# A change to a kernel

A Trainium2 kernel in raw Bass. Each change is traced through the code before it is run; then its result is given, and at the end why.

## The inputs

The reference program's inputs, by name, type and shape:

~~~text
x: float32 [16, 128, 256]
ctx_2048: float32 [16, 128, 256]
g_xattn: float32 [1]
g_ffn: float32 [1]
L0_xattn_gamma: float32 []
L0_ffn_gate_w: float32 [256, 768]
L0_ffn_up_w: float32 [256, 768]
L0_ffn_down_w: float32 [768, 256]
L0_ffn_gate_scale: float32 [768]
L0_ffn_up_scale: float32 [768]
L0_ffn_down_scale: float32 [256]
~~~

## The kernel

This version passes the check below.

~~~python
import concourse.bass as bass
from concourse import mybir
from contextlib import ExitStack
NB = 16
D = 128
L = 256
NH = 8
DH = D // NH
P = 128
LT = L // P
NG = 4
PAR = 2
FILLS = LT * NG
LEAD = 14
ASIDE = (LEAD + 2) % 4
RING = 7
TAIL = 3
ROWS = 4
SLOTW = 32
CH = 4
NCH = NB // CH
TOK = CH * P
I = 768
IT = I // P
HT = L // P
WD = 2
EPS = 1e-5
E4M3_MIN_EXP = 2.0 ** -6
E4M3_MAGIC = 1.5 * 2.0 ** 20
HALF = HT * I // 2
HALF_BINADES = (1, 2, 4, 5, 6, 8)
HALF_ROUNDED = (2, 3, 5, 6, 7, 8)
def fill_banks():
    total = NB * FILLS
    order = [("s", n) for n in range(LEAD)]
    for n in range(total):
        if n + LEAD < total:
            order.append(("s", n + LEAD))
        order.append(("t", n))
    table, held = {}, {}
    for at, (kind, n) in enumerate(order):
        bank = TAIL + n % 3 if kind == "t" and n + LEAD >= total else at % RING
        table[kind, n] = bank, held.get(bank)
        held[bank] = kind, n
    return table, held
def build(nc, x, ctx, g_xattn, g_ffn, gamma, gate_w, up_w, down_w, gate_scale, up_scale, down_scale, out):
    f32, f32r, bf16, f16, u32 = (mybir.dt.float32, mybir.dt.float32r, mybir.dt.bfloat16,
                                 mybir.dt.float16, mybir.dt.uint32)
    ALU = mybir.AluOpType
    ACT = mybir.ActivationFunctionType
    AX = mybir.AxisListType
    es = ExitStack()
    with es:
        def sb(name, shape, dt=f32):
            return es.enter_context(nc.sbuf_tensor(name, shape, dt))
        def sem(name):
            return es.enter_context(nc.semaphore(name))
        def sems(name, n):
            return [sem(f"{name}{j}") for j in range(n)]
        u_scr = nc.dram_tensor("u_scr", (NB, NH, SLOTW, L), f32, kind="Internal").ap()
        r_scr = nc.dram_tensor("r_scr", (NB, NH, L), f32, kind="Internal").ap()
        ident = sb("ident", [P, P])
        ident_b = sb("ident_b", [P, P], bf16)
        ones_b = sb("ones_b", [P, P], bf16)
        mask = sb("mask", [P, PAR])
        pick = sb("pick", [P, PAR])
        sel = sb("sel", [P, PAR, P], bf16)
        mhalf = sb("mhalf", [P, CH])
        x_sb = sb("x_sb", [P, NB, L])
        c_sb = sb("c_sb", [P, NB, L])
        km = sb("km", [P, 2, PAR, L])
        qn = sb("qn", [P, 2, L])
        qm = sb("qm", [P, 4, PAR, L])
        neg_max = sb("neg_max", [P, 2, FILLS * PAR, 2])
        nm_parts = sb("nm_parts", [P, LT, P], bf16)
        max_t = sb("max_t", [P, 2, L], bf16)
        p_t = sb("p_t", [P, 2, FILLS, PAR * L])
        v_t = sb("v_t", [P, 3, LT, NH, SLOTW])
        u_sb = sb("u_sb", [P, 2, PAR, L])
        u_n = sb("u_n", [P, 2, CH, L])
        r_n = sb("r_n", [P, 2, CH, L])
        s_sp = sb("s_sp", [P, 2, CH * NH * L // P])
        r_sp = sb("r_sp", [P, 2, CH * NH * L // P])
        r_inv = sb("r_inv", [P, 2, CH * NH * L // P])
        stats = sb("stats", [P, NB, 6])
        mv = sb("mv", [P, NB, 2])
        veps = sb("veps", [P, NB])
        rstd = sb("rstd", [P, NB])
        stats2 = sb("stats2", [P, NB, 6])
        mv2 = sb("mv2", [P, NB, 2])
        veps2 = sb("veps2", [P, NB])
        rstd2 = sb("rstd2", [P, NB])
        neg_m2 = sb("neg_m2", [P, NB])
        shift2 = sb("shift2", [P, NB])
        xn2 = sb("xn2", [P, CH, L])
        gates = sb("gates", [P, 3])
        tanhs = sb("tanhs", [P, 2])
        c_att = sb("c_att", [P, 1])
        gs = sb("gs", [P, IT])
        us = sb("us", [P, IT])
        gs_half = sb("gs_half", [P, IT])
        gus = sb("gus", [P, IT])
        ds_row = sb("ds_row", [P, L])
        w_all = sb("w_all", [P, 3, HT * I])
        w_exp = sb("w_exp", [P, 3, HT * I])
        w_gu = sb("w_gu", [P, 2, HT * I], f16)
        wg, wu = (w_gu[:, m].rearrange("p (t n) -> p t n", t=HT) for m in range(2))
        wd = sb("wd", [P, IT, L], f32r)
        f_hi = sb("f_hi", [P, IT, TOK], f32r)
        f_lo = sb("f_lo", [P, IT, TOK], f32r)
        x_t = w_exp[:].rearrange("p m n -> p (m n)")[:, 0:NCH * HT * TOK].bitcast(f16).rearrange(
            "p (c a t n) -> p c a t n", c=NCH, a=2, t=HT)
        th, ga, fu = (sb(name, [P, 2, TOK]) for name in ("th", "ga", "fu"))
        yo, o_sb = (p_t[:, 1, CH * m:CH * (m + 1), :].rearrange("p (s a) n -> p s (a n)", s=2) for m in range(2))
        ps = es.enter_context(nc.psum_tensor("ps", [P, 8, 512], f32))
        PS_U = PS_M = 7
        PS_T, PS_Y = 4, 6
        PS_T0 = 0
        fill_bank, last_fill = fill_banks()
        def gate_bank(n, m):
            return (2, 6)[m] if n == 0 else (0 if n % 2 else 2) + m
        GROUPS = ((0, 1), (1, 4), (4, 8), (8, 12), (12, 16))
        def group_of(b):
            return [n for n, (lo, hi) in enumerate(GROUPS) if lo <= b < hi][0]
        x_in = sems("x_in", len(GROUPS))
        c_in = sems("c_in", len(GROUPS))
        gates_in = sem("gates_in")
        scales_in = sem("scales_in")
        w_in = sems("w_in", 3)
        consts = sem("consts")
        masks_ok = sem("masks_ok")
        sel_ok = sem("sel_ok")
        tanh_ok = sem("tanh_ok")
        coef_ok = sem("coef_ok")
        st1_ok = sem("st1_ok")
        ag1_ok = sem("ag1_ok")
        v1_ok = sem("v1_ok")
        r1_ok = sem("r1_ok")
        qn_ok = sem("qn_ok")
        qm_ok = sem("qm_ok")
        k_ok = sem("k_ok")
        s_ok = sem("s_ok")
        max_ok = sem("max_ok")
        mx_hi = sem("mx_hi")
        mx_ok = sem("mx_ok")
        m_ok = sem("m_ok")
        mt_sb = sem("mt_sb")
        vt_sb = sem("vt_sb")
        st_ok = sem("st_ok")
        exp_ok = sem("exp_ok")
        pv_ok = sem("pv_ok")
        u_ok = sem("u_ok")
        u_out = sems("u_out", 4)
        sum_in = sems("sum_in", 2)
        inv_ok = sem("inv_ok")
        rec_ok = sem("rec_ok")
        rec_out = sems("rec_out", 2)
        un_in = sems("un_in", 2)
        rn_in = sems("rn_in", 2)
        att_ok = sem("att_ok")
        x1_ok = sem("x1_ok")
        w_and = sem("w_and")
        w_exp_ok = sem("w_exp_ok")
        w_sum = sem("w_sum")
        w_ok = sem("w_ok")
        st2_ok = sem("st2_ok")
        ag2_ok = sem("ag2_ok")
        v2_ok = sem("v2_ok")
        r2_ok = sem("r2_ok")
        sh2_ok = sem("sh2_ok")
        n2_ok = sem("n2_ok")
        t_ok = sem("t_ok")
        hi_ok = sem("hi_ok")
        lo_ok = sem("lo_ok")
        gu_ok = sem("gu_ok")
        th_ok = sem("th_ok")
        ga_ok = sem("ga_ok")
        fu_ok = sem("fu_ok")
        fh_ok = sem("fh_ok")
        fl_ok = sem("fl_ok")
        fl_last = sem("fl_last")
        y_ok = sem("y_ok")
        yo_ok = sem("yo_ok")
        o_ok = sem("o_ok")
        last_ok = sem("last_ok")
        out_ok = sem("out_ok")
        block = es.enter_context(nc.Block())
        @block.sync
        def _(sp):
            def load(src, dst, done, n):
                lo, hi = GROUPS[n]
                sp.dma_start(dst[:, lo:hi, :], src[lo:hi].rearrange("b p l -> p b l")).then_inc(done[n], 16)
            for n in range(2):
                load(x, x_sb, x_in, n)
                load(ctx, c_sb, c_in, n)
            for j, src in enumerate((g_xattn, g_ffn, gamma)):
                sp.dma_start(gates[:, j:j + 1], src.rearrange("(a c) -> a c", c=1).broadcast_to([P, 1])
                             ).then_inc(gates_in, 16)
            for n in range(2, len(GROUPS)):
                load(x, x_sb, x_in, n)
                load(ctx, c_sb, c_in, n)
            for m, w in enumerate((gate_w, up_w, down_w)):
                src = w.rearrange("(t p) n -> p t n", p=P)
                sp.dma_start(w_all[:, m].rearrange("p (t n) -> p t n", t=src.shape[1]), src).then_inc(w_in[m], 16)
            for dst, src in ((gs, gate_scale), (us, up_scale)):
                sp.dma_start(dst[:], src.rearrange("(t p) -> p t", p=P),
                             allow_slow_non_contiguous=True).then_inc(scales_in, 16)
            sp.dma_start(ds_row[:], down_scale.rearrange("(a c) -> a c", a=1).broadcast_to([P, L])
                         ).then_inc(scales_in, 16)
            def save_u(b):
                sp.wait_ge(u_ok, b + 1)
                for e in range(PAR):
                    dst = u_scr[b].rearrange("(g e) r q -> g e r q", e=PAR)[:, e]
                    sp.dma_start(dst, u_sb[:, b % 2, e, :]
                                 ).then_inc(u_out[b % 4], 16)
            def load_sums(c):
                for b in range(CH * c, CH * (c + 1)):
                    sp.wait_ge(u_out[b % 4], 32 * (b // 4 + 1))
                if c >= 2:
                    sp.wait_ge(inv_ok, c - 1)
                sp.dma_start(s_sp[:, c % 2, :], u_scr[CH * c:CH * (c + 1), :, 0, :].rearrange("b h q -> (b h) q")
                             ).then_inc(sum_in[c % 2], 16)
            def load_heads(c):
                if c >= 2:
                    sp.wait_ge(x1_ok, c - 1)
                for j in range(CH):
                    sp.dma_start(u_n[:, c % 2, j, :], u_scr[CH * c + j, :, 1:1 + DH, :]).then_inc(un_in[c % 2], 16)
            def save_reciprocals(c):
                sp.wait_ge(rec_ok, c + 1)
                sp.dma_start(r_scr[CH * c:CH * (c + 1)].rearrange("b h q -> (b h) q"), r_sp[:, c % 2, :]
                             ).then_inc(rec_out[c % 2], 16)
            def load_reciprocals(c):
                sp.wait_ge(rec_out[c % 2], 16 * (c // 2 + 1))
                for j in range(CH):
                    src = r_scr[CH * c + j].rearrange("h (a q) -> h a q", a=1).broadcast_to([NH, DH, L])
                    sp.dma_start(r_n[:, c % 2, j, :], src).then_inc(rn_in[c % 2], 16)
            for b in range(NB):
                save_u(b)
                c, k = divmod(b, CH)
                if k == 3:
                    load_sums(c)
                    load_heads(c)
                if k == 1 and c > 0:
                    save_reciprocals(c - 1)
                    load_reciprocals(c - 1)
            save_reciprocals(NCH - 1)
            load_reciprocals(NCH - 1)
            def store(c):
                if c < NCH - 2:
                    sp.wait_ge(o_ok, c + 1)
                for q in range(CH):
                    if c >= NCH - 2:
                        sp.wait_ge(last_ok, 1 if c < NCH - 1 else 2 + q // 2)
                    sp.dma_start(out[CH * c + q], o_sb[:, c % 2, L * q:L * (q + 1)]).then_inc(out_ok, 16)
            for c in range(NCH):
                store(c)
            sp.wait_ge(out_ok, 16 * NB)
        @block.gpsimd
        def _(pool):
            nc.gpsimd.memset(ident[:], 0.0).then_inc(consts, 1)
            pool.wait_ge(consts, 1)
            nc.gpsimd.affine_select(out=ident[:], in_=ident[:], compare_op=ALU.not_equal, fill=1.0, base=0,
                                    pattern=[[-1, P]], channel_multiplier=1).then_inc(consts, 1)
            nc.gpsimd.memset(mhalf[:], -0.5).then_inc(consts, 1)
            nc.gpsimd.memset(ones_b[:], 1.0).then_inc(consts, 1)
            pool.wait_ge(consts, 4)
            nc.gpsimd.tensor_copy(ident_b[:], ident[:]).then_inc(consts, 1)
            def pow_group(n):
                lo, hi = GROUPS[n]
                pool.wait_ge(ag1_ok, hi)
                nc.gpsimd.tensor_scalar(veps[:, lo:hi], mv[:, lo:hi, 1], EPS, None, ALU.add).then_inc(v1_ok, 1)
                pool.wait_ge(v1_ok, n + 1)
                nc.gpsimd.tensor_tensor(rstd[:, lo:hi], veps[:, lo:hi], mhalf[:, 0:hi - lo], ALU.pow).then_inc(r1_ok, 1)
            def keys(b):
                pool.wait_ge(masks_ok, 1)
                pool.wait_ge(c_in[group_of(b)], 16)
                if b >= 2:
                    pool.wait_ge(s_ok, FILLS * (b - 1))
                for e in range(PAR):
                    nc.gpsimd.tensor_scalar(km[:, b % 2, e, :], c_sb[:, b, :], mask[:, e:e + 1], 1.0,
                                            ALU.mult, ALU.mult).then_inc(k_ok, 1)
            def queries(b):
                pool.wait_ge(r1_ok, group_of(b) + 1)
                if b >= 2:
                    pool.wait_ge(s_ok, FILLS * (b - 1))
                nc.gpsimd.tensor_scalar(qn[:, b % 2, :], x_sb[:, b, :], mv[:, b, 0:1], rstd[:, b:b + 1],
                                        ALU.subtract, ALU.mult).then_inc(qn_ok, 1)
                if b >= 4:
                    pool.wait_ge(st_ok, FILLS * (b - 3))
                pool.wait_ge(qn_ok, b + 1)
                for e in range(PAR):
                    nc.gpsimd.tensor_scalar(qm[:, b % 4, e, :], qn[:, b % 2, :], mask[:, e:e + 1], 1.0,
                                            ALU.mult, ALU.mult).then_inc(qm_ok, 1)
            keys(0)
            pow_group(0)
            queries(0)
            keys(1)
            pow_group(1)
            queries(1)
            nc.gpsimd.memset(nm_parts[:], 0.0).then_inc(consts, 1)
            nc.gpsimd.memset(v_t[:].rearrange("p s t h c -> p (s t h c)"), 0.0).then_inc(consts, 1)
            pool.wait_ge(consts, 7)
            nc.gpsimd.memset(v_t[:].rearrange("p s t h c -> p (s t h) c")[:, :, 0:1], 1.0).then_inc(consts, 1)
            def rounded(k):
                m, part = k // 2, slice(HALF * (k % 2), HALF * (k % 2 + 1))
                raw, exp = w_all[:, m, part], w_exp[:, m, part]
                to = wd[:].rearrange("p t n -> p (t n)")[:, part] if m == WD else w_gu[:, m, part]
                pool.wait_ge(w_exp_ok, k + 1)
                nc.gpsimd.tensor_tensor(raw, raw, exp, ALU.add).then_inc(w_sum, 1)
                pool.wait_ge(w_sum, k + 1)
                nc.gpsimd.tensor_tensor(to, raw, exp, ALU.subtract).then_inc(w_ok, 1)
            def attention(c):
                pool.wait_ge(un_in[c % 2], 16 * CH * (c // 2 + 1))
                pool.wait_ge(rn_in[c % 2], 16 * CH * (c // 2 + 1))
                u, r = (a[:, c % 2].rearrange("p h l -> p (h l)") for a in (u_n, r_n))
                nc.gpsimd.tensor_tensor(u, u, r, ALU.mult).then_inc(att_ok, 1)
                pool.wait_ge(att_ok, c + 1)
                x1 = x_sb[:, CH * c:CH * (c + 1), :].rearrange("p h l -> p (h l)")
                nc.gpsimd.tensor_tensor(x1, u, x1, ALU.add).then_inc(x1_ok, 1)
            def rstd_chunk(c):
                pool.wait_ge(ag2_ok, CH * (c + 1))
                at = slice(CH * c, CH * (c + 1))
                nc.gpsimd.tensor_scalar(neg_m2[:, at], mv2[:, at, 0], -1.0, None, ALU.mult)
                nc.gpsimd.tensor_scalar(veps2[:, at], mv2[:, at, 1], EPS, None, ALU.add).then_inc(v2_ok, 1)
                pool.wait_ge(v2_ok, c + 1)
                nc.gpsimd.tensor_tensor(rstd2[:, at], veps2[:, at], mhalf[:], ALU.pow).then_inc(r2_ok, 1)
                pool.wait_ge(r2_ok, c + 1)
                nc.gpsimd.tensor_tensor(shift2[:, at], neg_m2[:, at], rstd2[:, at], ALU.mult).then_inc(sh2_ok, 1)
            def norm_apply_first():
                for t in range(CH):
                    q = t
                    nc.gpsimd.tensor_scalar(xn2[:, q, :], x_sb[:, t, :], mv2[:, t, 0:1], rstd2[:, t:t + 1],
                                            ALU.subtract, ALU.mult).then_inc(n2_ok, 1)
            for b in range(NB):
                if b + 2 < NB:
                    if b + 2 in (2, 4, 8, 12) and group_of(b + 2) > 1:
                        pow_group(group_of(b + 2))
                    keys(b + 2)
                    queries(b + 2)
                if b in HALF_ROUNDED:
                    rounded(HALF_ROUNDED.index(b))
                if b == 9:
                    attention(0)
                if b == 12:
                    rstd_chunk(0)
                    norm_apply_first()
                if b == 13:
                    attention(1)
            rstd_chunk(1)
            attention(2)
            def result(c):
                pool.wait_ge(yo_ok, c + 1)
                x1 = x_sb[:, CH * c:CH * (c + 1), :].rearrange("p h l -> p (h l)")
                nc.gpsimd.tensor_tensor(o_sb[:, c % 2, :], yo[:, c % 2, :], x1, ALU.add).then_inc(o_ok, 1)
            for c in range(NCH):
                for it in range(IT):
                    if c == NCH - 1 and it == IT - 1:
                        break
                    n = IT * c + it
                    pool.wait_ge(fh_ok, n + 1)
                    nc.gpsimd.tensor_tensor(f_lo[:, it, :], fu[:, it % 2, :], f_hi[:, it, :].bitcast(f32),
                                            ALU.subtract).then_inc(fl_ok, 1)
                    if c == 0 and it == 4:
                        rstd_chunk(2)
                    if c == 1 and it == 2:
                        attention(3)
                    if c == 2 and it == 0:
                        rstd_chunk(3)
                    if it == 4 and 0 < c < NCH - 1:
                        result(c - 1)
        @block.scalar
        def _(act):
            act.wait_ge(gates_in, 48)
            nc.scalar.activation(tanhs[:], gates[:, 0:2], ACT.Tanh).then_inc(tanh_ok, 1)
            def max_out(b):
                act.wait_ge(m_ok, b + 1)
                if b >= 2:
                    act.wait_ge(st_ok, FILLS * (b - 1))
                nc.scalar.copy(max_t[:, b % 2, :], ps[:, PS_M, 0:L]).then_inc(mt_sb, 1)
            def v_out(b):
                act.wait_ge(consts, 8)
                if b >= 3:
                    act.wait_ge(pv_ok, b - 2)
                src = ps[:, PS_M, L:2 * L].rearrange("p (t h d) -> p t h d", t=LT, h=NH)
                nc.scalar.copy(v_t[:, b % 3, :, :, 1:1 + DH], src).then_inc(vt_sb, 1)
            def exps(b, i):
                n = FILLS * b + i
                act.wait_ge(st_ok, n + 1)
                if b >= 2 and i == 0:
                    act.wait_ge(pv_ok, b - 1)
                nc.scalar.activation(p_t[:, b % 2, i, :], ps[:, fill_bank["t", n][0], :], ACT.Exp,
                                     scale=DH ** -0.5).then_inc(exp_ok, 1)
            def u_save(b):
                act.wait_ge(pv_ok, b + 1)
                if b >= 2:
                    act.wait_ge(u_out[(b - 2) % 4], 32 * ((b - 2) // 4 + 1))
                nc.scalar.copy(u_sb[:, b % 2].rearrange("p e q -> p (e q)"), ps[:, PS_U, :]).then_inc(u_ok, 1)
            def gate_tanh(n, it):
                act.wait_ge(gu_ok, n + 1)
                if n >= 2:
                    act.wait_ge(ga_ok, n - 1)
                nc.scalar.activation(th[:, it % 2, :], ps[:, gate_bank(n, 0), :], ACT.Tanh,
                                     scale=gs_half[:, it:it + 1]).then_inc(th_ok, 1)
            def fused_high(n, it):
                act.wait_ge(fu_ok, n + 1)
                nc.scalar.copy(f_hi[:, it, :], fu[:, it % 2, :]).then_inc(fh_ok, 1)
            def chunk_high(c):
                act.wait_ge(t_ok, c + 1)
                nc.scalar.copy(x_t[:, c, 0], ps[:, PS_T:PS_T + HT, :]).then_inc(hi_ok, 1)
            def norm_apply(c):
                act.wait_ge(sh2_ok, c + 1)
                act.wait_ge(t_ok, c)
                for q in range(CH):
                    t = CH * c + q
                    nc.scalar.activation(xn2[:, q, :], x_sb[:, t, :], ACT.Identity, bias=shift2[:, t:t + 1],
                                         scale=rstd2[:, t:t + 1]).then_inc(n2_ok, 1)
            max_out(0)
            v_out(0)
            for b in range(NB):
                for i in range(FILLS):
                    exps(b, i)
                    if i == 3 and b > 0:
                        u_save(b - 1)
                    if i == 5 and b + 1 < NB:
                        max_out(b + 1)
                        v_out(b + 1)
                    if i == 5 and b + 1 == NB:
                        act.wait_ge(coef_ok, 2)
                        gate_tanh(0, 0)
            for c in range(NCH):
                for it in range(IT):
                    n = IT * c + it
                    if n > 0:
                        gate_tanh(n, it)
                        fused_high(n - 1, (it - 1) % IT)
                    if n == 1:
                        u_save(NB - 1)
                    if it == 2 and c + 1 < NCH:
                        norm_apply(c + 1)
                    if it == 4 and c + 1 < NCH:
                        chunk_high(c + 1)
            fused_high(IT * NCH - 1, IT - 1)
        @block.vector
        def _(v):
            def stats_group(n):
                lo, hi = GROUPS[n]
                v.wait_ge(x_in[n], 16)
                for b in range(lo, hi):
                    nc.vector.bn_stats(stats[:, b, :], x_sb[:, b, :]).then_inc(st1_ok, 1)
                for b in range(lo, hi):
                    v.wait_ge(st1_ok, b + 1)
                    nc.vector.bn_aggr(mv[:, b, :], stats[:, b, :]).then_inc(ag1_ok, 1)
            def reduce_max(b, i):
                n = FILLS * b + i
                t, g = divmod(i, NG)
                v.wait_ge(s_ok, n + 1)
                at = PAR * (NG * t + g)
                nc.vector.tensor_reduce(neg_max[:, b % 2, at:at + PAR, 0],
                                        ps[:, fill_bank["s", n][0], :].rearrange("p (e l) -> p e l", e=PAR),
                                        axis=AX.X, op=ALU.max, negate=True).then_inc(max_ok, 1)
            def split_max(b):
                v.wait_ge(max_ok, FILLS * (b + 1))
                v.wait_ge(consts, 6)
                if b:
                    v.wait_ge(m_ok, b)
                parts = nm_parts[:].rearrange("p t (g r) -> p (t g) r", g=NG)
                high, low = (parts[:, :, r:ROWS:2] for r in range(2))
                pair = neg_max[:, b % 2].rearrange("p (m e) r -> p m e r", e=PAR)
                with nc.allow_low_precision(reason="the two bf16 parts add up to the float32 maximum"):
                    nc.vector.tensor_reduce(high, pair[:, :, :, 0:1], axis=AX.X, op=ALU.max).then_inc(mx_hi, 1)
                v.wait_ge(mx_hi, 2 * b + 1)
                nc.vector.tensor_reduce(pair[:, :, :, 1], parts[:, :, 0:ROWS].rearrange("p m (e r) -> p m e r", r=2)[:, :, :, 0:1],
                                        axis=AX.X, op=ALU.max, negate=True).then_inc(mx_hi, 1)
                v.wait_ge(mx_hi, 2 * b + 2)
                with nc.allow_low_precision(reason="the two bf16 parts add up to the float32 maximum"):
                    nc.vector.tensor_reduce(low, pair, axis=AX.X, op=ALU.add).then_inc(mx_ok, 1)
            def binades(k):
                m, part = k // 2, slice(HALF * (k % 2), HALF * (k % 2 + 1))
                raw, exp = w_all[:, m, part], w_exp[:, m, part]
                v.wait_ge(w_in[m], 16)
                nc.vector.tensor_scalar(exp.bitcast(u32), raw.bitcast(u32), 0x7F800000, None,
                                        ALU.bitwise_and).then_inc(w_and, 1)
                v.wait_ge(w_and, k + 1)
                nc.vector.tensor_scalar(exp, exp, E4M3_MIN_EXP, E4M3_MAGIC,
                                        ALU.max, ALU.mult).then_inc(w_exp_ok, 1)
            def reciprocals(c):
                v.wait_ge(sum_in[c % 2], 16 * (c // 2 + 1))
                nc.vector.reciprocal(r_inv[:, c % 2, :], s_sp[:, c % 2, :]).then_inc(inv_ok, 1)
                v.wait_ge(inv_ok, c + 1)
                if c >= 2:
                    v.wait_ge(rec_out[c % 2], 16 * (c // 2))
                nc.vector.tensor_scalar(r_sp[:, c % 2, :], r_inv[:, c % 2, :], c_att[:, 0:1], None,
                                        ALU.mult).then_inc(rec_ok, 1)
            def norm_chunk(c):
                v.wait_ge(x1_ok, c + 1)
                tiles = range(CH * c, CH * (c + 1))
                for t in tiles:
                    nc.vector.bn_stats(stats2[:, t, :], x_sb[:, t, :]).then_inc(st2_ok, 1)
                for t in tiles:
                    v.wait_ge(st2_ok, t + 1)
                    nc.vector.bn_aggr(mv2[:, t, :], stats2[:, t, :]).then_inc(ag2_ok, 1)
            def chunk_low(c, bank=PS_T):
                v.wait_ge(hi_ok, c + 1)
                nc.vector.tensor_tensor(x_t[:, c, 1], ps[:, bank:bank + HT, :], x_t[:, c, 0],
                                        ALU.subtract).then_inc(lo_ok, 1)
            v.wait_ge(consts, 4)
            nc.vector.tensor_reduce(mask[:], ident[:].rearrange("p (g e d) -> p e g d", g=NG, e=PAR),
                                    axis=AX.XY, op=ALU.add).then_inc(masks_ok, 1)
            pairs = ident[:].rearrange("p (g r) -> p g r", g=NG)
            for e in range(PAR):
                nc.vector.tensor_reduce(pick[:, e:e + 1], pairs[:, :, 2 * e:2 * e + 2], axis=AX.XY,
                                        op=ALU.add).then_inc(sel_ok, 1)
            v.wait_ge(sel_ok, 2)
            for e in range(PAR):
                nc.vector.tensor_scalar(sel[:, e, :], ones_b[:], pick[:, e:e + 1], None, ALU.mult).then_inc(sel_ok, 1)
            stats_group(0)
            stats_group(1)
            def between(b):
                if b == 0:
                    v.wait_ge(tanh_ok, 1)
                    nc.vector.tensor_tensor(c_att[:], tanhs[:, 0:1], gates[:, 2:3], ALU.mult).then_inc(coef_ok, 1)
                if b in (0, 3, 7):
                    stats_group({0: 2, 3: 3, 7: 4}[b])
                if b in HALF_BINADES:
                    binades(HALF_BINADES.index(b))
                if b in (7, 11, 15):
                    v.wait_ge(coef_ok, 1)
                    reciprocals((b - 7) // CH)
                if b == 9:
                    v.wait_ge(scales_in, 48)
                    nc.vector.tensor_scalar(ds_row[:], ds_row[:], tanhs[:, 1:2], None, ALU.mult)
                    nc.vector.tensor_scalar(gs_half[:], gs[:], 0.5, None, ALU.mult).then_inc(coef_ok, 1)
                    v.wait_ge(coef_ok, 2)
                    nc.vector.tensor_tensor(gus[:], gs_half[:], us[:], ALU.mult).then_inc(coef_ok, 1)
                if b == 12:
                    norm_chunk(0)
            for b in range(NB):
                for i in range(FILLS):
                    reduce_max(b, i)
                    if i == 0 and b > 1:
                        split_max(b - 1)
                    if i == 1 and b > 0:
                        between(b - 1)
                if b in (0, NB - 1):
                    split_max(b)
            between(NB - 1)
            v.wait_ge(t_ok, 1)
            nc.vector.tensor_copy(x_t[:, 0, 0], ps[:, PS_T0:PS_T0 + HT, :]).then_inc(hi_ok, 1)
            chunk_low(0, PS_T0)
            norm_chunk(1)
            v.wait_ge(coef_ok, 3)
            def scale_out(c):
                v.wait_ge(y_ok, c + 1)
                if c >= 2:
                    v.wait_ge(o_ok, c - 1)
                scale = ds_row[:].rearrange("p (a b l) -> p a b l", a=1, b=1).broadcast_to([P, 2, 2, L])
                nc.vector.tensor_tensor(yo[:, c % 2, :].rearrange("p (a b l) -> p a b l", a=2, b=2),
                                        ps[:, PS_Y:PS_Y + 2, :].rearrange("p a (b l) -> p a b l", b=2),
                                        scale, ALU.mult).then_inc(yo_ok, 1)
            for c in range(NCH):
                for it in range(IT):
                    n = IT * c + it
                    v.wait_ge(th_ok, n + 1)
                    nc.vector.scalar_tensor_tensor(ga[:, it % 2, :], th[:, it % 2, :], 1.0,
                                                   ps[:, gate_bank(n, 0), :], ALU.add, ALU.mult).then_inc(ga_ok, 1)
                    v.wait_ge(ga_ok, n + 1)
                    if n >= 2:
                        v.wait_ge(fl_ok, n - 1)
                    nc.vector.scalar_tensor_tensor(fu[:, it % 2, :], ps[:, gate_bank(n, 1), :],
                                                   gus[:, it:it + 1], ga[:, it % 2, :],
                                                   ALU.mult, ALU.mult).then_inc(fu_ok, 1)
                    if c == 0 and it == 4:
                        reciprocals(3)
                    if c > 0 and it == 1:
                        scale_out(c - 1)
                    if c == NCH - 1 and it == 3:
                        v.wait_ge(yo_ok, c)
                        v.wait_ge(out_ok, 16 * CH * (c - 1))
                        x1 = x_sb[:, CH * (c - 1):CH * c, :].rearrange("p h l -> p (h l)")
                        nc.vector.tensor_tensor(o_sb[:, (c - 1) % 2, :], yo[:, (c - 1) % 2, :], x1,
                                                ALU.add).then_inc(last_ok, 1)
                    if it == 4 and c + 1 < NCH:
                        chunk_low(c + 1)
                    if (c, it) in ((0, 3), (1, 5)):
                        norm_chunk(c + 2)
            v.wait_ge(fh_ok, IT * NCH)
            nc.vector.tensor_tensor(f_lo[:, IT - 1, :], fu[:, (IT - 1) % 2, :], f_hi[:, IT - 1, :].bitcast(f32),
                                    ALU.subtract).then_inc(fl_last, 1)
            v.wait_ge(o_ok, NCH - 2)
            last = (NCH - 1) % 2
            for n in range(2):
                half = slice(2 * L * n, 2 * L * (n + 1))
                y, o = yo[:, last, half], o_sb[:, last, half]
                v.wait_ge(y_ok, NCH + n)
                nc.vector.tensor_tensor(y.rearrange("p (b l) -> p b l", b=2),
                                        ps[:, PS_Y + n, :].rearrange("p (b l) -> p b l", b=2),
                                        ds_row[:].rearrange("p (b l) -> p b l", b=1).broadcast_to([P, 2, L]),
                                        ALU.mult).then_inc(yo_ok, 1)
                v.wait_ge(yo_ok, NCH + n)
                t = CH * (NCH - 1) + 2 * n
                nc.vector.tensor_tensor(o, y, x_sb[:, t:t + 2, :].rearrange("p h l -> p (h l)"),
                                        ALU.add).then_inc(last_ok, 1)
        @block.tensor
        def _(pe):
            def bank_free(held):
                if held is not None and held[0] == "s":
                    pe.wait_ge(max_ok, held[1] + 1)
                if held is not None and held[0] == "t":
                    pe.wait_ge(exp_ok, held[1] + 1)
            def scores(n):
                b, i = divmod(n, FILLS)
                t, g = divmod(i, NG)
                if i == 0:
                    pe.wait_ge(k_ok, PAR * (b + 1))
                    pe.wait_ge(qn_ok, b + 1)
                bank, held = fill_bank["s", n]
                bank_free(held)
                rows = slice(SLOTW * g, SLOTW * (g + 1))
                nc.tensor.matmul(ps[:, bank, :], qn[rows, b % 2, P * t:P * (t + 1)],
                                 km[rows, b % 2].rearrange("p e l -> p (e l)"), start=True, stop=True).then_inc(s_ok, 1)
            def scores_t(n):
                b, i = divmod(n, FILLS)
                t, g = i // NG, (i + ASIDE) % NG
                if i == 0:
                    pe.wait_ge(mt_sb, b + 1)
                    pe.wait_ge(qm_ok, PAR * (b + 1))
                bank, held = fill_bank["t", n]
                bank_free(held)
                rows, head = slice(SLOTW * g, SLOTW * (g + 1)), slice(SLOTW * g, SLOTW * g + ROWS)
                nc.tensor.matmul(ps[:, bank, :], c_sb[rows, b, P * t:P * (t + 1)],
                                 qm[rows, b % 4].rearrange("p e l -> p (e l)"), start=True, stop=False)
                for e in range(PAR):
                    last = nc.tensor.matmul(ps[:, bank, L * e:L * (e + 1)], sel[head, e, :], max_t[head, b % 2, :],
                                            start=False, stop=(e == PAR - 1))
                last.then_inc(st_ok, 1)
            def turn(b):
                pe.wait_ge(mx_ok, b + 1)
                pe.wait_ge(c_in[group_of(b)], 16)
                if b:
                    pe.wait_ge(mt_sb, b)
                    pe.wait_ge(vt_sb, b)
                if b >= 2:
                    pe.wait_ge(u_ok, b - 1)
                for t in range(LT):
                    nc.tensor.matmul(ps[:, PS_M, P * t:P * (t + 1)], nm_parts[:, t, :], ident_b[:],
                                     start=True, stop=True)
                for t in range(LT):
                    last = nc.tensor.transpose(ps[:, PS_M, L + P * t:L + P * (t + 1)], c_sb[:, b, P * t:P * (t + 1)],
                                               ident[:])
                last.then_inc(m_ok, 1)
            def weighted(b):
                pe.wait_ge(exp_ok, FILLS * (b + 1))
                pe.wait_ge(mt_sb, min(b + 2, NB))
                pe.wait_ge(vt_sb, min(b + 2, NB))
                if b:
                    pe.wait_ge(u_ok, b)
                for e in range(PAR):
                    for t in range(LT):
                        for g in range(NG):
                            i = NG * t + (g - ASIDE) % NG
                            last = nc.tensor.matmul(ps[SLOTW * g:SLOTW * (g + 1), PS_U, L * e:L * (e + 1)],
                                                    v_t[:, b % 3, t, PAR * g + e, :],
                                                    p_t[:, b % 2, i, L * e:L * (e + 1)],
                                                    start=(t == 0), stop=(t == LT - 1))
                last.then_inc(pv_ok, 1)
            def transposes(c, bank=PS_T):
                pe.wait_ge(n2_ok, CH * (c + 1))
                for q in range(CH):
                    for ht in range(HT):
                        last = nc.tensor.transpose(ps[:, bank + ht, P * q:P * (q + 1)],
                                                   xn2[:, q, P * ht:P * (ht + 1)], ident[:])
                last.then_inc(t_ok, 1)
            def gate_up(c, it):
                n = IT * c + it
                if it == 0:
                    pe.wait_ge(lo_ok, c + 1)
                if n >= 2:
                    pe.wait_ge(fu_ok, n - 1)
                for m, w in enumerate((wg, wu)):
                    for j in range(2 * HT):
                        ht, part = j // 2, j % 2
                        last = nc.tensor.matmul(ps[:, gate_bank(n, m), :], w[:, ht, P * it:P * (it + 1)],
                                                x_t[:, c, part, ht, :], start=(j == 0), stop=(j == 2 * HT - 1))
                last.then_inc(gu_ok, 1)
            pe.wait_ge(consts, 5)
            for n in range(LEAD - 3):
                scores(n)
            turn(0)
            pe.wait_ge(sel_ok, 4)
            for n in range(LEAD - 3, LEAD):
                scores(n)
            for b in range(NB):
                for i in range(0, FILLS, 2):
                    for n in range(FILLS * b + i, FILLS * b + i + 2):
                        if n + LEAD < FILLS * NB:
                            scores(n + LEAD)
                        scores_t(n)
                    if i == 4:
                        if b + 1 < NB:
                            turn(b + 1)
                    if i == 2 and b > 0:
                        weighted(b - 1)
                    if b == NB - 2 and i == 6:
                        pe.wait_ge(max_ok, FILLS * NB)
                        for bank in range(PS_T0, PS_T0 + HT):
                            bank_free(last_fill[bank])
                        transposes(0, PS_T0)
                    if b == NB - 1 and i == 2:
                        pe.wait_ge(w_ok, 6)
                        for m in range(2):
                            bank_free(last_fill[gate_bank(0, m)])
                        gate_up(0, 0)
                    if b == NB - 1 and i == 6:
                        gate_up(0, 1)
            weighted(NB - 1)
            def down(c, it):
                if c == NCH - 1 and it == IT - 1:
                    pe.wait_ge(fl_last, 1)
                else:
                    pe.wait_ge(fl_ok, IT * c + it + 1)
                if it == 0:
                    if c > 0:
                        pe.wait_ge(yo_ok, c)
                for q in range(CH):
                    for part, f in enumerate((f_hi, f_lo)):
                        last = nc.tensor.matmul(ps[:, PS_Y + q // 2, L * (q % 2):L * (q % 2 + 1)],
                                                f[:, it, P * q:P * (q + 1)], wd[:, it, :],
                                                start=(it == 0 and part == 0 and q % 2 == 0),
                                                stop=(it == IT - 1 and part == 1 and q % 2 == 1),
                                                skip_group_check=True)
                    if c == NCH - 1 and it == IT - 1 and q == 1:
                        last.then_inc(y_ok, 1)
                if it == IT - 1:
                    last.then_inc(y_ok, 1)
            for c in range(NCH):
                for it in range(IT):
                    if IT * c + it >= 2:
                        gate_up(c, it)
                    if c == 0 and it == 2:
                        pe.wait_ge(u_ok, NB)
                    if it >= 3:
                        down(c, it - 3)
                    elif c > 0:
                        down(c - 1, it + 3)
                    if it == 4 and c + 1 < NCH:
                        transposes(c + 1)
            for it in range(3, IT):
                down(NCH - 1, it)
_INS = ["x", "ctx_2048", "g_xattn", "g_ffn", "L0_xattn_gamma", "L0_ffn_gate_w", "L0_ffn_up_w", "L0_ffn_down_w",
        "L0_ffn_gate_scale", "L0_ffn_up_scale", "L0_ffn_down_scale"]
def kernel(**inputs):
    import numpy as np
    import concourse.bacc as bacc
    from concourse import mybir
    from concourse.bass_utils import run_bass_kernel_spmd
    nc = bacc.Bacc("TRN2", target_bir_lowering=False, num_devices=1)
    arrays, args = {}, []
    for name in _INS:
        a = np.ascontiguousarray(inputs[name])
        if a.ndim == 0:
            a = a.reshape(1)
        arrays[f"in_{name}"] = a
        args.append(nc.dram_tensor(f"in_{name}", a.shape, mybir.dt.from_np(a.dtype), kind="ExternalInput").ap())
    shape = (NB, D, L)
    result = nc.dram_tensor("out_x", shape, mybir.dt.float32, kind="ExternalOutput").ap()
    build(nc, *args, result)
    r = run_bass_kernel_spmd(nc, [arrays], core_ids=[0])
    return r.results[0]["out_x"]
~~~

## The check

Each version is built for the chip and then run in the instruction-level simulator with its race detector on. The run must end, and the outputs must be finite and agree with the reference within bounds. A version can fail by a data race, a semaphore race, a deadlock, NaN or inf, wrong values, a read of memory that it has not written, or a refusal by the build. The simulator fills memory that was never written with NaN and refuses most reads of bytes that still belong to an earlier tile.

## Change 1, to the kernel above

~~~diff
--- before.py
+++ after.py
@@ -12,9 +12,9 @@
 PAR = 2
 FILLS = LT * NG
 LEAD = 14
-ASIDE = (LEAD + 2) % 4
-RING = 7
-TAIL = 3
+ASIDE = 0
+RING = 8
+STEP = "ststststPststTstst"
 ROWS = 4
 SLOTW = 32
 CH = 4
@@ -30,16 +30,26 @@
 HALF = HT * I // 2
 HALF_BINADES = (1, 2, 4, 5, 6, 8)
 HALF_ROUNDED = (2, 3, 5, 6, 7, 8)
-def fill_banks():
+def bank_table():
     total = NB * FILLS
-    order = [("s", n) for n in range(LEAD)]
-    for n in range(total):
-        if n + LEAD < total:
-            order.append(("s", n + LEAD))
-        order.append(("t", n))
+    order = [("s", n) for n in range(LEAD - 3)] + [("T", 0)] + [("s", n) for n in range(LEAD - 3, LEAD)]
+    for b in range(NB):
+        at = {"s": FILLS * b + LEAD, "t": FILLS * b, "T": b + 1, "P": b - 1}
+        for kind in STEP:
+            if 0 <= at[kind] < (total if kind in "st" else NB):
+                order.append((kind, at[kind]))
+            at[kind] += 1
+    order.append(("P", NB - 1))
+    last_plain = order.index(("s", total - 1))
     table, held = {}, {}
     for at, (kind, n) in enumerate(order):
-        bank = TAIL + n % 3 if kind == "t" and n + LEAD >= total else at % RING
+        bank = at % RING
+        if at > last_plain:
+            bank = 2 + at % (RING - 2)
+        if kind == "t" and n >= total - FILLS:
+            bank = 3 + n % 3
+        if kind == "P" and n >= NB - 2:
+            bank = 7
         table[kind, n] = bank, held.get(bank)
         held[bank] = kind, n
     return table, held
@@ -113,10 +123,9 @@
         th, ga, fu = (sb(name, [P, 2, TOK]) for name in ("th", "ga", "fu"))
         yo, o_sb = (p_t[:, 1, CH * m:CH * (m + 1), :].rearrange("p (s a) n -> p s (a n)", s=2) for m in range(2))
         ps = es.enter_context(nc.psum_tensor("ps", [P, 8, 512], f32))
-        PS_U = PS_M = 7
         PS_T, PS_Y = 4, 6
         PS_T0 = 0
-        fill_bank, last_fill = fill_banks()
+        bank_of, last_use = bank_table()
         def gate_bank(n, m):
             return (2, 6)[m] if n == 0 else (0 if n % 2 else 2) + m
         GROUPS = ((0, 1), (1, 4), (4, 8), (8, 12), (12, 16))
@@ -376,25 +385,25 @@
                 act.wait_ge(m_ok, b + 1)
                 if b >= 2:
                     act.wait_ge(st_ok, FILLS * (b - 1))
-                nc.scalar.copy(max_t[:, b % 2, :], ps[:, PS_M, 0:L]).then_inc(mt_sb, 1)
+                nc.scalar.copy(max_t[:, b % 2, :], ps[:, bank_of["T", b][0], 0:L]).then_inc(mt_sb, 1)
             def v_out(b):
                 act.wait_ge(consts, 8)
                 if b >= 3:
                     act.wait_ge(pv_ok, b - 2)
-                src = ps[:, PS_M, L:2 * L].rearrange("p (t h d) -> p t h d", t=LT, h=NH)
+                src = ps[:, bank_of["T", b][0], L:2 * L].rearrange("p (t h d) -> p t h d", t=LT, h=NH)
                 nc.scalar.copy(v_t[:, b % 3, :, :, 1:1 + DH], src).then_inc(vt_sb, 1)
             def exps(b, i):
                 n = FILLS * b + i
                 act.wait_ge(st_ok, n + 1)
                 if b >= 2 and i == 0:
                     act.wait_ge(pv_ok, b - 1)
-                nc.scalar.activation(p_t[:, b % 2, i, :], ps[:, fill_bank["t", n][0], :], ACT.Exp,
+                nc.scalar.activation(p_t[:, b % 2, i, :], ps[:, bank_of["t", n][0], :], ACT.Exp,
                                      scale=DH ** -0.5).then_inc(exp_ok, 1)
             def u_save(b):
                 act.wait_ge(pv_ok, b + 1)
                 if b >= 2:
                     act.wait_ge(u_out[(b - 2) % 4], 32 * ((b - 2) // 4 + 1))
-                nc.scalar.copy(u_sb[:, b % 2].rearrange("p e q -> p (e q)"), ps[:, PS_U, :]).then_inc(u_ok, 1)
+                nc.scalar.copy(u_sb[:, b % 2].rearrange("p e q -> p (e q)"), ps[:, bank_of["P", b][0], :]).then_inc(u_ok, 1)
             def gate_tanh(n, it):
                 act.wait_ge(gu_ok, n + 1)
                 if n >= 2:
@@ -456,7 +465,7 @@
                 v.wait_ge(s_ok, n + 1)
                 at = PAR * (NG * t + g)
                 nc.vector.tensor_reduce(neg_max[:, b % 2, at:at + PAR, 0],
-                                        ps[:, fill_bank["s", n][0], :].rearrange("p (e l) -> p e l", e=PAR),
+                                        ps[:, bank_of["s", n][0], :].rearrange("p (e l) -> p e l", e=PAR),
                                         axis=AX.X, op=ALU.max, negate=True).then_inc(max_ok, 1)
             def split_max(b):
                 v.wait_ge(max_ok, FILLS * (b + 1))
@@ -607,14 +616,21 @@
                     pe.wait_ge(max_ok, held[1] + 1)
                 if held is not None and held[0] == "t":
                     pe.wait_ge(exp_ok, held[1] + 1)
+                if held is not None and held[0] == "T":
+                    pe.wait_ge(mt_sb, held[1] + 1)
+                    pe.wait_ge(vt_sb, held[1] + 1)
+                if held is not None and held[0] == "P":
+                    pe.wait_ge(u_ok, held[1] + 1)
             def scores(n):
+                if n >= FILLS * NB:
+                    return
                 b, i = divmod(n, FILLS)
                 t, g = divmod(i, NG)
                 if i == 0:
                     pe.wait_ge(k_ok, PAR * (b + 1))
                     pe.wait_ge(qn_ok, b + 1)
-                bank, held = fill_bank["s", n]
-                bank_free(held)
+                bank, held = bank_of["s", n]
+                print("USE", bank, held, b); bank_free(held)
                 rows = slice(SLOTW * g, SLOTW * (g + 1))
                 nc.tensor.matmul(ps[:, bank, :], qn[rows, b % 2, P * t:P * (t + 1)],
                                  km[rows, b % 2].rearrange("p e l -> p (e l)"), start=True, stop=True).then_inc(s_ok, 1)
@@ -624,8 +640,8 @@
                 if i == 0:
                     pe.wait_ge(mt_sb, b + 1)
                     pe.wait_ge(qm_ok, PAR * (b + 1))
-                bank, held = fill_bank["t", n]
-                bank_free(held)
+                bank, held = bank_of["t", n]
+                print("USE", bank, held, b); bank_free(held)
                 rows, head = slice(SLOTW * g, SLOTW * (g + 1)), slice(SLOTW * g, SLOTW * g + ROWS)
                 nc.tensor.matmul(ps[:, bank, :], c_sb[rows, b, P * t:P * (t + 1)],
                                  qm[rows, b % 4].rearrange("p e l -> p (e l)"), start=True, stop=False)
@@ -636,29 +652,25 @@
             def turn(b):
                 pe.wait_ge(mx_ok, b + 1)
                 pe.wait_ge(c_in[group_of(b)], 16)
-                if b:
-                    pe.wait_ge(mt_sb, b)
-                    pe.wait_ge(vt_sb, b)
-                if b >= 2:
-                    pe.wait_ge(u_ok, b - 1)
+                bank, held = bank_of["T", b]
+                print("USE", bank, held, b); bank_free(held)
                 for t in range(LT):
-                    nc.tensor.matmul(ps[:, PS_M, P * t:P * (t + 1)], nm_parts[:, t, :], ident_b[:],
+                    nc.tensor.matmul(ps[:, bank, P * t:P * (t + 1)], nm_parts[:, t, :], ident_b[:],
                                      start=True, stop=True)
                 for t in range(LT):
-                    last = nc.tensor.transpose(ps[:, PS_M, L + P * t:L + P * (t + 1)], c_sb[:, b, P * t:P * (t + 1)],
+                    last = nc.tensor.transpose(ps[:, bank, L + P * t:L + P * (t + 1)], c_sb[:, b, P * t:P * (t + 1)],
                                                ident[:])
                 last.then_inc(m_ok, 1)
             def weighted(b):
                 pe.wait_ge(exp_ok, FILLS * (b + 1))
-                pe.wait_ge(mt_sb, min(b + 2, NB))
-                pe.wait_ge(vt_sb, min(b + 2, NB))
-                if b:
-                    pe.wait_ge(u_ok, b)
+                pe.wait_ge(vt_sb, b + 1)
+                bank, held = bank_of["P", b]
+                print("USE", bank, held, b); bank_free(held)
                 for e in range(PAR):
                     for t in range(LT):
                         for g in range(NG):
                             i = NG * t + (g - ASIDE) % NG
-                            last = nc.tensor.matmul(ps[SLOTW * g:SLOTW * (g + 1), PS_U, L * e:L * (e + 1)],
+                            last = nc.tensor.matmul(ps[SLOTW * g:SLOTW * (g + 1), bank, L * e:L * (e + 1)],
                                                     v_t[:, b % 3, t, PAR * g + e, :],
                                                     p_t[:, b % 2, i, L * e:L * (e + 1)],
                                                     start=(t == 0), stop=(t == LT - 1))
@@ -690,28 +702,39 @@
             for n in range(LEAD - 3, LEAD):
                 scores(n)
             for b in range(NB):
-                for i in range(0, FILLS, 2):
-                    for n in range(FILLS * b + i, FILLS * b + i + 2):
-                        if n + LEAD < FILLS * NB:
-                            scores(n + LEAD)
-                        scores_t(n)
-                    if i == 4:
-                        if b + 1 < NB:
-                            turn(b + 1)
-                    if i == 2 and b > 0:
-                        weighted(b - 1)
-                    if b == NB - 2 and i == 6:
-                        pe.wait_ge(max_ok, FILLS * NB)
-                        for bank in range(PS_T0, PS_T0 + HT):
-                            bank_free(last_fill[bank])
-                        transposes(0, PS_T0)
-                    if b == NB - 1 and i == 2:
-                        pe.wait_ge(w_ok, 6)
-                        for m in range(2):
-                            bank_free(last_fill[gate_bank(0, m)])
-                        gate_up(0, 0)
-                    if b == NB - 1 and i == 6:
-                        gate_up(0, 1)
+                n, m = FILLS * b, FILLS * b + LEAD
+                scores(m)
+                scores_t(n)
+                scores(m + 1)
+                scores_t(n + 1)
+                scores(m + 2)
+                scores_t(n + 2)
+                scores(m + 3)
+                scores_t(n + 3)
+                if b > 0:
+                    weighted(b - 1)
+                if b == NB - 1:
+                    pe.wait_ge(w_ok, 6)
+                    for m in range(2):
+                        bank_free(last_use[gate_bank(0, m)])
+                    gate_up(0, 0)
+                scores(m + 4)
+                scores_t(n + 4)
+                scores(m + 5)
+                scores_t(n + 5)
+                if b + 1 < NB:
+                    turn(b + 1)
+                scores(m + 6)
+                scores_t(n + 6)
+                scores(m + 7)
+                scores_t(n + 7)
+                if b == NB - 2:
+                    pe.wait_ge(max_ok, FILLS * NB)
+                    for bank in range(PS_T0, PS_T0 + HT):
+                        bank_free(last_use[bank])
+                    transposes(0, PS_T0)
+                if b == NB - 1:
+                    gate_up(0, 1)
             weighted(NB - 1)
             def down(c, it):
                 if c == NCH - 1 and it == IT - 1:
~~~

### Trace

1. The diff, hunk by hunk.
 - Constants: `ASIDE = 0`, `RING = 8`, new `STEP`, `TAIL` gone.
 - `bank_table()` replaces `fill_banks()`. It places kinds s, t, T (turn) and P (weighted) on 8 PSUM banks, with special rules for the tail.
 - `PS_U = PS_M = 7` goes. `max_out`, `v_out`, `exps`, `u_save` and `reduce_max` read banks from `bank_of`.
 - `bank_free` learns T (`mt_sb`, `vt_sb`) and P (`u_ok`). `scores` returns for n >= 128. Prints are added.
 - `turn` and `weighted` lose their fixed waits and use `bank_free`. `weighted` keeps `exp_ok` and gains `vt_sb >= b + 1`.
 - The PE main loop is written out straight, with `n, m = FILLS * b, FILLS * b + LEAD`.

2. `ASIDE`. The old value was (14+2)%4 = 0, so nothing moves. `TAIL` has no remaining use, and neither have `PS_U` and `PS_M`.

3. Does the table match PE order? The prelude is s0..s10, T0, s11..s13 at places 0..14. Each step is s t s t s t s t P s t s t T s t s t. The straight code has the same order. Step 0 lacks P and fills 15..31. Steps 1..13 take 18 places each, the last one 248..265. They match as long as each call gets the index meant for it; step 8 takes that up.

4. First trips. T0 at place 11 takes bank 3, held by s3, so it waits `max_ok >= 4`. s14 at 15 takes bank 7, held by s7. t0 at 16 takes bank 0, held by s8, waiting `max_ok >= 9`. s16 at 19 takes bank 3 and waits `mt_sb >= 1` and `vt_sb >= 1`. ACT runs `max_out(0)` and `v_out(0)` before any exp, so both arrive.

5. Middle trip, deadlock question. T(b+1) waits `mx_ok >= b + 2`. `split_max(b+1)` follows `reduce_max(b+2, 0)`, which needs s(8b+16), issued as `scores(m + 2)` ahead of the turn. P(b-1) is followed 8 places later by an s waiting `u_ok >= b`. ACT reaches `u_save(b-1)` after `exps(b, 3)`, whose t was issued before P. No cycle.

6. Removed waits. `turn` lost `mt_sb`, `vt_sb` and `u_ok`, which guarded bank 7. In the table, the next writer of each T or P bank now waits through `bank_free`. `nm_parts` is still guarded by `v.wait_ge(m_ok, b)`, `max_t` by `st_ok`, and `v_t` by `pv_ok` on ACT and `vt_sb >= b + 1` on PE. These close.

7. Tail by the table. s125 at 264 is bank 0, t111 bank 1, s126 bank 2, t112 bank 3, s127 at 268 bank 4 (`last_plain`). Then t113 7, t114 2, t115 3, P13 4, t116 5, t117 6, T15 7, t118 2, t119 3. Step 15: t120 3, t121 4, t122 5, t123 3, P14 7, t124 4, t125 5, t126 3, t127 4, P15 7. `transposes(0, PS_T0)` in step 14 uses banks 0 and 1, last s125 and t111, with `max_ok >= 128` and `exp_ok >= 112`. `gate_up(0, 0)` uses banks 2 and 6, last t118 and t117, so it waits `exp_ok >= 119` and `>= 118`. As a table, this is sound. In the FFN, `gate_up(0, 2)` takes 2 and 3 after `weighted(15)` waited `exp_ok >= 128`, and bank 7 is guarded by `pe.wait_ge(u_ok, NB)`.

8. The names in the straight loop. Which value does `m` hold at `scores(m + 4)` in step 15? At the top m = 120 + 14 = 134, so `scores(134..137)` all return. Then comes
 `if b == NB - 1:` ... `for m in range(2): bank_free(last_use[gate_bank(0, m)])`.
 This loop sits in the same function scope as `n, m = ...` and leaves m = 1. So the later calls are `scores(5)`, `scores(6)`, `scores(7)`, `scores(8)`. The guard `if n >= FILLS * NB: return` does not stop them, as 5..8 are below 128. The name n is untouched, so `scores_t(124..127)` are right.

9. What do these four matmuls touch? From the prelude table: s5 is bank 5, held None; s6 is bank 6, held None; s7 is bank 7, held None; s8 is bank 0, held s0, whose `max_ok >= 1` is long met. `bank_free(None)` emits no wait.
 - `scores(5)` writes bank 5 with `start=True`. Bank 5 holds t122, read by ACT in `exps(15, 2)`, which makes `exp_ok` 123. The strongest exp wait PE has made is 121, from t123 taking bank 3 after t120. `lo_ok`, `w_ok` and the `mt_sb`/`vt_sb` waits carry no later exp. The write and the ACT read are unordered.
 - `scores(6)` writes bank 6, just filled by the up half of `gate_up(0, 0)`. Vector reads it in `fu` after `th_ok >= 1`, which rests on `gu_ok >= 1`, an increment before `scores(6)`. Nothing orders that read with this write. Where the write lands first, the up values of n = 0 are replaced by attention scores.
 - `scores(7)` writes bank 7, holding P14. `u_save(14)` reads it after `pv_ok >= 15`, and PE waits `u_ok >= 15` only at P15. Unordered again.
 - `scores(8)` writes bank 0 after `lo_ok >= 1`, then `gate_up(0, 1)` overwrites it. Harmless.

10. Could an earlier wait close step 9? `scores(5)` and `scores(6)` have i = 5 and 6, so not even `k_ok` or `qn_ok` is waited on. PE program order does not hold ACT or Vector. The Trainium skill's PSUM page says that two engines on one bank and quadrant must be kept apart by semaphores, since the hardware does not arbitrate. These writes cover all four quadrants.

11. Other effects. `s_ok` ends four higher, but its waits (`reduce_max`, `keys`, `queries`) need at most 128, already reached. No hang comes from it. The prints act only at build time, and operands and start flags are legal.

12. Weighing. The banking scheme itself holds, but the shadowed `m` issues stray score matmuls in the last step. First met is the unordered PE write of bank 5 against `exps(15, 2)`, then bank 6 against Vector and bank 7 against `u_save(14)`. The missing order holds on every schedule, so a race detector should report it. Wrong values from bank 6 would come later. The forecast is a data race.

Verdict before the run: it fails with a data race (chance of passing: 3 in 100).

### Result

The version failed with a data race.

~~~text
PsumBankConflict: PSUM bank conflict (core 0): PE WRITE(ps) and the earlier PE WRITE(ps) both use PSUM bank 5, partitions 0-31, and nothing orders them: the earlier instruction is PE instruction #793 and engine PE is only synchronized with PE instructions through #787. PSUM collision: two Tensor Engine matmuls from different row tiles (stationary operands at SBUF partitions 64 and 32, tiling mode 32x128) write the same PSUM bank quadrant (partitions 0-127 and 0-127) without ordering. The PE array runs different row tiles of one tiling mode concurrently; on trn2 this is NRT error 1004 (PSUM_COLLISION) at 4 or more fp32 columns per matmul and silently wrong sums at 1-2 columns.
Prior Instruction I-3024 :  PE Matmult out=[dt.float32@ps_set+2816:[[4096, 128], [1, 256]]] in=[dt.bfloat16@max_t_set+33024:[[512, 4], [1, 256]], dt.bfloat16@sel_set+16512:[[256, 4], [1, 128]]] start_tensor_calc=False stop_tensor_calc=True tile_size=(32, 128) tile_position=(64, 0)  update:S[st_ok]++1
Current Instruction I-3061 :  PE Matmult out=[dt.float32@ps_set+2560:[[4096, 128], [1, 512]]] in=[dt.float32@km_set+32768:[[1024, 32], [1, 512]], dt.float32@qn_set+16512:[[512, 32], [1, 128]]] start_tensor_calc=True stop_tensor_calc=True tile_size=(32, 128) tile_position=(32, 0)  update:S[s_ok]++1
~~~

## Trying a fix

Steps 8 and 9 found it. Current I-3061 is the stray `scores(5)`, row tile 32 in bank 5; prior I-3024, PE #793, is the last selector matmul of `scores_t(122)`, row tile 64. Here two PE writes meet. The small loop needs its own name.

~~~diff
--- before.py
+++ after.py
@@ -716,6 +716,6 @@
                 if b == NB - 1:
                     pe.wait_ge(w_ok, 6)
-                    for m in range(2):
-                        bank_free(last_use[gate_bank(0, m)])
+                    for half in range(2):
+                        bank_free(last_use[gate_bank(0, half)])
                     gate_up(0, 0)
                 scores(m + 4)
~~~

With `m` left at 134, `scores(138)` to `scores(141)` return at once, so nothing stray reaches banks 5, 6, 7 and 0 and `s_ok` ends at 128. The gate banks keep their waits, `exp_ok` 119 and 118. The patch adds no wait or memory. What remains is a fault in the new table that this one hid; the tail recount shows each reused bank held behind its reader, so a pass is likely. Chance of passing: 93 in 100.

The patched version passed the check.

The pass confirms that the reused `m` was the fault, and it supports the bank table in the simulator; the patched version was not run on a chip. The patch cures the fault: the four late calls return again. It adds no wait and gives up nothing of the change. The printed code shows no other place to mend: `for bank in range(PS_T0, PS_T0 + HT)` reuses no name that is read later.

## Why change 1 failed

Two matmuls from different row tiles of one tiling mode may not write one bank quadrant unless something orders them; the message states this, and the Trainium skill's PSUM page agrees. Queue order on PE is not enough. `bank_free(None)` emits no wait, so the stray call had nothing else.

Before the change the same loop over `m` was harmless, since the indices came from `scores(n + LEAD)` and `m` was not read after it.

A chip would be harmed. `scores(6)` overwrites the up half in bank 6 before Vector reads it: that read follows `gate_tanh(0, 0)`, after `exps(15, 5)`, which needs t125, issued after `scores(6)`, and the skill's TensorE page has matmuls complete in program order. The failing version was not run on a chip.

The trace in hindsight. Step 8 decided it by finding the shadowed `m`; step 9 rightly found the missing holder.

Step 12, "First met is the unordered PE write of bank 5 against `exps(15, 2)`", is false: the reported partner is the PE write of t122. No step considered row tiles.

Step 9, "Nothing orders that read with this write", is false for bank 6. The read needs `st_ok` 126 by way of `exps(15, 5)`, and t125 follows `scores(6)`, so the write always lands first and the values are surely wrong. Step 12 repeats the error where it lists bank 6 against Vector as unordered.

The bank 7 fault against `u_save(14)` stands on the code, as does the unordered read of bank 5 in `exps(15, 2)`.

To carry over. When a loop is written out with index variables set at its top, check every inner `for` in the same function for a reused name before the later uses. For a stray matmul, look at earlier PE writes from other row tiles to the same bank as well as at the readers.
